# A change to a kernel

A Trainium2 kernel in raw Bass. Each change is traced through the code before it is run; then its result is given, and at the end why.

## The inputs

From the reference program:

~~~python
kernel_name = 'mk_early_fusion_d2_tok_img512_r4_1bf166'
~~~

The reference program's inputs, by name, type and shape:

~~~text
x: float32 [32, 3, 96, 96]
txt: float32 [32, 77, 128]
L0_tok_W_main: float32 [64, 768]
L0_tok_b_main: float32 [64]
L0_tok_W_sx: float32 [16, 768]
L0_tok_b_sx: float32 [16]
L0_tok_W_sy: float32 [16, 768]
L0_tok_b_sy: float32 [16]
L0_tok_ln_g: float32 [128]
L0_tok_ln_b: float32 [128]
L0_attn_qkv1_w: float32 [128, 384]
L0_attn_qkv2_w: float32 [128, 384]
L0_attn_proj_w: float32 [128, 128]
L0_attn_conv1_w: float32 [16, 6]
L0_attn_conv1_b: float32 [16]
L0_attn_conv2_w: float32 [4, 16]
L0_attn_conv2_b: float32 [4]
L0_attn_chain_logit: float32 []
L0_ffn_Wg: float32 [128, 8]
L0_ffn_W1: float32 [8, 128, 256]
L0_ffn_b1: float32 [8, 256]
L0_ffn_W2: float32 [8, 256, 128]
L0_ffn_b2: float32 [8, 128]
L1_attn_Wq: float32 [128, 128]
L1_attn_bq: float32 [128]
L1_attn_Wk: float32 [128, 128]
L1_attn_bk: float32 [128]
L1_attn_Wv: float32 [128, 128]
L1_attn_bv: float32 [128]
L1_attn_Wo: float32 [128, 128]
L1_attn_bo: float32 [128]
L1_attn_rel_k: float32 [137, 16]
L1_attn_rel_v: float32 [137, 16]
L1_ffn_router_w: float32 [128, 8]
L1_ffn_router_b: float32 [8]
L1_ffn_Wi: float32 [8, 128, 512]
L1_ffn_Wh: float32 [8, 128, 512]
L1_ffn_b: float32 [8, 512]
L1_ffn_Wo: float32 [8, 128, 128]
L1_ffn_bo: float32 [8, 128]
~~~

## The kernel

This version passes the check below. Parts that the changes do not touch are left out, as marked.

~~~python
from contextlib import ExitStack, contextmanager
import numpy as np
import concourse.bass as bass
from concourse import mybir
F32 = mybir.dt.float32
F16 = mybir.dt.float16
ALU = mybir.AluOpType
ACT = mybir.ActivationFunctionType
AX_X = mybir.AxisListType.X
B = 32
NT = 36
TX = 77
N = NT + TX
D = 128
H = 8
DK = D // H
LN_EPS = 1e-5
BANK = 512
HB = 4
class Steps:
    def __init__(self, engine, sem, loop=0, per=0):
        self.engine, self.sem, self.base, self.per, self.n = engine, sem, loop * per, per, 0
    def done(self, instruction):
        instruction.then_inc(self.sem, 1)
        self.n += 1
        self.engine.wait_ge(self.sem, self.base + self.n)
    def close(self):
        assert self.n == self.per, (self.n, self.per)
class Phase:
# ... lines 30 to 37 left out
    def sb(self, name, shape, dtype=F32):
        return self.ctx.enter_context(self.nc.sbuf_tensor(f"{self.name}_{name}", shape, dtype))
    def sem(self, name):
        self.sems.append(self.nc.alloc_semaphore(f"{self.name}_{name}"))
        return self.sems[-1]
# ... lines 43 to 52 left out
def ln_tiles(ph, tag, parts):
    return {n: ph.sb(f"{tag}_{n}", [parts, B, 6] if n == "stats" else [parts, B])
            for n in ("stats", "sum", "diff", "var", "std", "rstd", "offset")}
def ln_variance(dve, steps, t, images, var_ready):
    st = t["stats"][:, images]
    dve.tensor_tensor(t["sum"][:, images], st[:, :, 1], st[:, :, 4], ALU.add).then_inc(steps.sem, 1)
    dve.tensor_tensor(t["diff"][:, images], st[:, :, 1], st[:, :, 4], ALU.subtract).then_inc(steps.sem, 1)
    steps.n += 2
    steps.done(dve.tensor_tensor(t["var"][:, images], st[:, :, 2], st[:, :, 5], ALU.add))
    steps.done(dve.scalar_tensor_tensor(t["diff"][:, images], t["diff"][:, images], D / 4.0, t["diff"][:, images], ALU.mult, ALU.mult))
    dve.tensor_tensor(t["var"][:, images], t["diff"][:, images], t["var"][:, images], ALU.add).then_inc(var_ready, 1)
def ln_scale(dve, steps, t, images, scale_ready):
    steps.done(dve.reciprocal(t["rstd"][:, images], t["std"][:, images]))
    dve.scalar_tensor_tensor(t["offset"][:, images], t["sum"][:, images], -0.5, t["rstd"][:, images], ALU.mult, ALU.mult)\
       .then_inc(scale_ready, 1)
def scores_of(ps):
    return ps[0:N, :, 4 * N:4 * N + 32].rearrange("p k (i e) -> p k i e", e=8)
def norm_and_turn(nc, name, h, hT, ps, ident, eps, hn=None, gate=None, gate_in=None, gate_count=0):
    M, G, BY_ACT = 8, B // 8, 6
    BY_DVE = M - BY_ACT
    with Phase(nc, name) as ph:
        if hn is None:
            hn = ph.sb("hn", [N, B, D])
        t = ln_tiles(ph, "ln", N)
        names = "stats_done var_ready std_ready scale_ready dve_step by_act by_dve turned moved gated".split()
        s = {n: ph.sem(n) for n in names}
        def images(g):
            return slice(M * g, M * g + M)
        with ph.block() as block:
            @block.vector
            def _(dve):
# ... lines 84 to 87 left out
                def scale(g):
# ... lines 89 to 92 left out
                        dve.tensor_scalar(hn[:, b, :], h[:, b, :], t["rstd"][:, b:b + 1], t["offset"][:, b:b + 1],
                                          ALU.mult, ALU.add).then_inc(s["by_dve"], 1)
# ... lines 95 to 103 left out
            def _(pe):
# ... lines 105 to 112 left out
                for g in range(G):
                    for i in range(M):
# ... lines 115 to 119 left out
                        tr = pe.transpose(ps[:, b // 4, (b % 4) * N:(b % 4 + 1) * N], hn[:, b, :], ident[0:N, 0:N])
# ... lines 121 to 129 left out
            def _(act):
                def root(g):
                    act.wait_ge(s["var_ready"], g + 1)
                    act.activation(t["std"][:, images(g)], t["var"][:, images(g)], ACT.Sqrt, bias=eps[0:N], scale=1.0 / D)\
                       .then_inc(s["std_ready"], 1)
                root(0)
                for g in range(G):
                    act.wait_ge(s["scale_ready"], g + 1)
                    for b in range(M * g, M * g + BY_ACT):
                        act.activation(hn[:, b, :], h[:, b, :], ACT.Identity, bias=t["offset"][:, b:b + 1],
                                       scale=t["rstd"][:, b:b + 1]).then_inc(s["by_act"], 1)
# ... lines 141 to 147 left out
def front(nc, h, hT, ps, ident, eps, dram, next_loads, w_chain, next_in):
    CW, M, G, PARTS = 14, 8, B // 8, 4
    COLS = M * NT
    with Phase(nc, "front") as ph:
        sb = ph.sb
        xv, xh = sb("xv", [128, 3, B * 6, CW]), sb("xh", [128, 3, B, CW, 6])
        w_main, w_x, w_y = sb("w_main", [128, 2, 3, 64]), sb("w_x", [128, PARTS, 3, 32]), sb("w_y", [128, PARTS, 3, 32])
        bias, gain, shift = sb("bias", [D, 1]), sb("gain", [NT, D]), sb("shift", [NT, D])
        tokT, tok = sb("tokT", [D, 2, COLS]), sb("tok", [NT, 2, M, D])
        hn = sb("hn", [N, 2, M, D])
# ... lines 158 to 160 left out
        s = {n: ph.sem(n) for n in names}
        x_in = [ph.sem(f"x_in{g}") for g in range(G)]
        txt_in = [ph.sem(f"txt_in{g}") for g in range(G)]
        def images(g):
            return slice(M * g, M * g + M)
        with ph.block() as block:
            @block.sync
            def _(sp):
                sp.dma_start(w_x[:], dram["tok_w_x"]).then_inc(s["weights_in"], 16)
                for g in range(G):
                    rows = slice(6 * M * g, 6 * M * (g + 1))
                    sp.dma_start(xv[:, :, rows, :], dram["x_v"][:, :, rows, :]).then_inc(x_in[g], 16)
# ... lines 173 to 175 left out
                    sp.dma_start(xh[:, :, images(g)], dram["x_h"][:, :, images(g)]).then_inc(x_in[g], 16)
                    if g == 0:
                        sp.dma_start(bias[:], dram["tok_bias"]).then_inc(s["small_in"], 16)
                        sp.dma_start(gain[:], dram["tok_gain"].partition_broadcast(NT)).then_inc(s["small_in"], 16)
                        sp.dma_start(shift[:], dram["tok_shift"].partition_broadcast(NT)).then_inc(s["small_in"], 16)
                    sp.dma_start(h[NT:N, images(g), :], dram["txt"][images(g)].rearrange("b t d -> t b d")).then_inc(txt_in[g], 16)
# ... lines 182 to 185 left out
            def _(pe):
                def embed(g, steps):
                    for i in steps:
                        p, c = (1, 2, 0, 3)[i // 3], i % 3
                        rows = slice(6 * M * g, 6 * M * (g + 1))
# ... lines 191 to 201 left out
                def turn_tokens(g):
                    pe.wait_ge(s["tokT_ready"], g + 1)
                    after(pe, s["tok_normed"], M * (g - 1))
                    for i in range(M):
                        tr = pe.transpose(ps[0:NT, 2 + 2 * (g % 2) + i // 4, i % 4 * D:(i % 4 + 1) * D],
                                          tokT[:, g % 2, i * NT:(i + 1) * NT], ident[:])
                    tr.then_inc(s["tok_turned"], 1)
                def turn_rows(g):
                    for half in range(2):
                        after(pe, s["hT_ready"], 2 * (g - 1) + half + 1)
                        for i in range(4 * half, 4 * half + 4):
                            pe.wait_ge(s["row_normed"], M * g + i + 1)
                            tr = pe.transpose(ps[:, 6 + half, i % 4 * N:(i % 4 + 1) * N], hn[:, g % 2, i, :], ident[0:N, 0:N])
                        tr.then_inc(s["row_turned"], 1)
# ... lines 216 to 228 left out
            def _(act):
                def move_tokens(g):
                    act.wait_ge(s["tokens_made"], g + 1)
                    after(act, s["tok_turned"], g - 1)
                    act.activation(tokT[:, g % 2], ps[:, g % 2, 0:COLS], ACT.Identity, bias=bias[:]).then_inc(s["tokT_ready"], 1)
                def root(g, t, parts, var, std):
                    act.wait_ge(s[var], g + 1)
                    act.activation(t["std"][:, images(g)], t["var"][:, images(g)], ACT.Sqrt, bias=eps[0:parts], scale=1.0 / D)\
                       .then_inc(s[std], 1)
                def norm_tokens(g):
                    act.wait_ge(s["tok_scale"], g + 1)
                    after(act, s["h_ready"], g - 1)
                    for i in range(M):
                        b = M * g + i
                        act.activation(tok[:, g % 2, i, :], ps[0:NT, 2 + 2 * (g % 2) + i // 4, i % 4 * D:(i % 4 + 1) * D], ACT.Identity,
                                       bias=tok_ln["offset"][:, b:b + 1], scale=tok_ln["rstd"][:, b:b + 1]).then_inc(s["tok_normed"], 1)
                def norm_rows(g):
                    act.wait_ge(s["row_scale"], g + 1)
                    after(act, s["row_turned"], 2 * (g - 1))
                    for i in range(M):
                        b = M * g + i
                        act.activation(hn[:, g % 2, i, :], h[:, b, :], ACT.Identity, bias=row_ln["offset"][:, b:b + 1],
                                       scale=row_ln["rstd"][:, b:b + 1]).then_inc(s["row_normed"], 1)
                def move_rows(g):
                    for half in range(2):
                        act.wait_ge(s["row_turned"], 2 * g + half + 1)
                        b = M * g + 4 * half
                        act.activation(hT[:, b:b + 4, :], ps[:, 6 + half, 0:4 * N].rearrange("p (b n) -> p b n", n=N),
                                       ACT.Copy).then_inc(s["hT_ready"], 1)
# ... lines 258 to 276 left out
            def _(dve):
# ... lines 278 to 284 left out
                def row_stats(g, which):
                    for i in which:
                        dve.bn_stats(row_ln["stats"][:, M * g + i, :], h[:, M * g + i, :]).then_inc(s["row_stats"], 1)
# ... lines 288 to 291 left out
                def shifts(g):
                    dve.wait_ge(s["gained"], g + 1)
                    dve.tensor_tensor(h[0:NT, images(g), :], tok[:, g % 2], shift[:].unsqueeze(1).broadcast_to([NT, M, D]),
                                      ALU.add).then_inc(s["h_ready"], 1)
                dve.wait_ge(s["small_in"], 48)
                for g in range(G + 1):
                    if g < G:
                        tok_stats(g)
                        ln_variance(dve, tok_steps, tok_ln, images(g), s["tok_var"])
                    if g:
                        dve.wait_ge(s["h_ready"], g)
                        dve.wait_ge(txt_in[g - 1], 16)
                        row_stats(g - 1, range(0, 3))
                    if g < G:
                        dve.wait_ge(s["tok_std"], g + 1)
                        ln_scale(dve, tok_steps, tok_ln, images(g), s["tok_scale"])
                    if g:
                        row_stats(g - 1, range(3, M))
                        dve.wait_ge(s["row_stats"], M * g)
                        ln_variance(dve, row_steps, row_ln, images(g - 1), s["row_var"])
                    if g < G:
                        gains(g)
                    if g:
                        dve.wait_ge(s["row_std"], g)
# ... lines 316 to 322 stand in the diff
    UNITS, STEPS, PAIRS = 15, 8, 4
    HALF = HB * N
    PV, FIRST = N + DK, 6
    CA, CB, GA, X, Y = 0, 2, 4, 6, 7
    SCORED = (0, 2, 4, 6)
    maps = nc.dram_tensor("la_maps", (SAVED, N, C, W), F32, kind="Internal").ap()
    with Phase(nc, "la") as ph:
        sb = ph.sb
        w_m, w_n = sb("w_m", [D, 2, 128]), sb("w_n", [D, 2, 128])
        w_v, w_out = sb("w_v", [D, 2 * D]), sb("w_out", [D, D])
        which, half_mask = sb("which", [128, 2]), sb("half_mask", [128, 2])
        key_hot, w1_rows = sb("key_hot", [128, 4]), sb("w1_rows", [128, 16])
        g_hot, w2_rows = sb("g_hot", [128, 8]), sb("w2_rows", [128, 4])
# ... lines 336 to 350 stand in the diff
        hid, opened = sb("hid", [128, 4, 2, HALF]), sb("opened", [128, 2, 2, HALF])
        gate = sb("gate", [N, 4, W])
        diff, soft = sb("diff", [N, W]), sb("soft", [N, W])
        mix, ET = sb("mix", [N, 2, W]), sb("ET", [N, W])
        T, ych, yT = sb("T", [N, D]), sb("ych", [128, 4, N]), sb("yT", [128, N])
        top, total, inv = sb("top", [N, 2, H]), sb("total", [N, 2 * H]), sb("inv", [N, 2 * H])
        mix_top, mix_total, mix_inv = sb("mix_top", [N, H]), sb("mix_total", [N, H]), sb("mix_inv", [N, H])
        names = ("zeroed act_setup dve_setup qk_made qk_ready S_made half_made S_out ST_out top_ready shifted "
# ... lines 359 to 371 stand in the diff
            return slice(i * N, (i + 1) * N)
        def two(x):
            return x.rearrange("p (k c) -> p k c", k=2)
        def banks(bank, parts=N):
            return ps[0:parts, bank:bank + 2, 0:HALF]
        def by_head(x):
            return x.rearrange("p (h n) -> p h n", h=H)
# ... lines 379 to 384 left out
        def maps_of(n, g):
            return bass.AP(maps.tensor, (n % SAVED * N + g) * C * W, [[G * C * W, R], [W, 8], [1, W]])
        with ph.block() as block:
            @block.sync
            def _(sp):
                sp.wait_ge(s["zeroed"], 1)
                def maps_in(n, g):
                    at = G * n + g
                    if at >= RING:
                        sp.wait_ge(s["conv_made"], UNITS * ((at - RING) // G) + 2 * ((at - RING) % G) + 2)
                    sp.dma_start(pairs[:, at % RING, :], maps_of(n, g)).then_inc(ring[at % RING], 16)
                def last_row_in(n):
                    after(sp, s["conv_made"], UNITS * (n - 1))
# ... lines 398 to 451 left out
            def _(pool):
                pool.memset(left[:], 0.0).then_inc(s["zeroed"], 1)
                for p in PERIODS:
                    m, c, f, z = p - 1, p, p + 2, p + 3
                    if ok(f):
                        pool.wait_ge(s["inv_ready"], f + 1)
                        for i in range(2):
                            x = P[:, f % 2, i, :, 0:N]
                            pool.tensor_tensor(x, x, per_head(inv[:, i * H:(i + 1) * H]), ALU.mult).then_inc(s["P_ready"], 1)
                    if ok(c):
                        after(pool, s["soft_ready"], c)
                        pool.tensor_tensor(diff[:], S[:, c % 4, 1], S[:, c % 4, 0], ALU.subtract).then_inc(s["diff_ready"], 1)
# ... lines 464 to 473 left out
                    if ok(m):
                        pool.wait_ge(s["E_inv"], m + 1)
                        x = by_head(mix[:, m % 2])
                        pool.tensor_tensor(x, x, per_head(mix_inv[:]), ALU.mult).then_inc(s["E_ready"], 1)
            @block.tensor
            def _(pe):
                def conv(c, g):
# ... lines 481 to 485 left out
                    for i in range(4 if g < G else 1):
# ... lines 487 to 490 left out
                        elif i % 2 == 0 and g:
                            pe.wait_ge(s["hid_ready"], UNITS * c + u - 1)
                        rows = slice(32 * i, 32 * i + 32)
# ... lines 494 to 499 left out
                def gates(c, g):
# ... lines 501 to 505 left out
                    pe.wait_ge(s["hid_ready"], UNITS * c + (2 * g + 2 if g < G else UNITS))
# ... lines 507 to 510 left out
                def score(z, i, part):
# ... lines 512 to 522 left out
                    for t in range(2):
                        for bank in range(2):
                            j = 2 * part + bank
                            rows = slice(32 * j, 32 * j + 32)
# ... lines 527 to 530 left out
                def turn_softmax(f, i):
                    pe.wait_ge(s["P_ready"], 2 * f + i + 1)
                    after(pe, s["ln_ready"], 2 * f)
                    for hd in range(H):
                        tr = pe.transpose(ps[0:N, (CB, CA)[i] + hd // HB, col(hd % HB)], P[:, f % 2, i, hd, 0:N], ident[0:N, 0:N])
                    tr.then_inc(s["PT_made"], 1)
                def values(f):
                    pe.wait_ge(s["S_out"], 2 * min(f + 2, B))
                    pe.matmul(ps[0:N, X, 0:2 * D], hT[:, f, :], w_v[:], start=True, stop=True).then_inc(s["V_made"], 1)
# ... lines 540 to 545 left out
                def left_product(f):
# ... lines 547 to 554 left out
                    mm.then_inc(s["tail_made"], 1)
                def turn_mix(e):
                    pe.wait_ge(s["E_ready"], e + 1)
                    after(pe, s["opened_ready"], PAIRS * min(e + 3, B))
                    after(pe, s["qk_ready"], min(e + 6, B))
                    for hd in range(H):
                        tr = pe.transpose(ps[0:N, GA + hd // HB, col(hd % HB)], mix[:, e % 2, col(hd)], ident[0:N, 0:N])
                    tr.then_inc(s["ET_made"], 1)
# ... lines 563 to 568 left out
                def chain(b):
                    pe.wait_ge(s["tail_logged"], b + 1)
                    attend(X, T[:], PT[:, 0]).then_inc(s["chain_made"], 1)
                def base(e):
                    pe.wait_ge(s["ET_ready"], e + 1)
                    after(pe, s["added"], e)
                    after(pe, s["S_out"], 2 * min(e + 6, B))
                    attend(Y, V1[:, e % 5], ET[:]).then_inc(s["base_made"], 1)
                def project(b):
                    after(pe, s["ET_ready"], b - 5)
                    after(pe, s["opened_ready"], PAIRS * min(b - 3, B))
                    for side, w in enumerate((w_n, w_m)):
                        for t in range(2):
                            mm = pe.matmul(ps[:, GA, col(2 * side + t)], w[:, t, :], hT[:, b, :], start=True, stop=True)
                    mm.then_inc(s["qk_made"], 1)
# ... lines 584 to 589 stand in the diff
                    e, f = p - 2, p + 2
                    for g in range(STEPS):
                        if g == 0 and ok(p + 1):
# ... lines 593 to 602 left out
                    if ok(f):
                        turn_softmax(f, 0)
                        turn_softmax(f, 1)
                        values(f)
                        right_product(f)
                    if ok(e):
                        turn_mix(e)
                    if ok(f):
                        left_product(f)
                    if ok(e):
                        base(e)
                    if ok(p + 4):
# ... lines 615 to 620 stand in the diff
                    act.wait_ge(s["conv_made"], UNITS * c + u + 1)
                    if u >= 4:
                        act.wait_ge(s["gate_made"], STEPS * c + (u - 4) // 2 + 1)
# ... lines 624 to 626 left out
                    act.activation(hid[:, u % 4, 0:n], ps[:, bank:bank + n, 0:HALF], ACT.Gelu_apprx_tanh, bias=b1[:])\
                       .then_inc(s["hid_ready"], 1)
                def open_gates(c, pair):
                    act.wait_ge(s["gate_made"], STEPS * c + 2 * pair + 2)
                    after(act, gates_in[pair % 2], 64 * ((PAIRS * c + pair) // 2))
                    act.activation(opened[:, pair % 2], ps[:, GA:GA + 2, 0:HALF], ACT.Tanh, bias=b2[:], scale=0.5)\
                       .then_inc(s["opened_ready"], 1)
                def turned_scores(z, i):
# ... lines 635 to 637 left out
                    act.activation(as_scored(ST[:, i]), scored(), ACT.Copy).then_inc(s["ST_out"], 1)
                def turned_softmax(f):
                    act.wait_ge(s["PT_made"], 2 * f + 1)
                    after(act, s["chain_made"], f)
                    act.activation(two(PT[:, 0]), banks(CB), ACT.Copy).then_inc(s["PT1_out"], 1)
                def raise_mix(m):
                    act.wait_ge(s["mixed"], m + 1)
                    act.activation(mix[:, m % 2], mix[:, m % 2], ACT.Exp, scale=0.5).then_inc(s["E_raised"], 1)
# ... lines 646 to 649 left out
                def raise_difference(c):
                    act.wait_ge(s["abs_ready"], c + 1)
                    act.activation(soft[:], soft[:], ACT.Exp, scale=-1.0).then_inc(s["abs_raised"], 1)
                def softplus(c):
                    act.wait_ge(s["abs_raised"], c + 1)
                    act.activation(soft[:], soft[:], ACT.Ln, bias=one[0:N]).then_inc(s["soft_logged"], 1)
                def log_right(f):
                    act.wait_ge(s["prod_made"], 2 * f + 1)
                    act.activation(two(Cr[:, f % 3]), banks(CB), ACT.Ln, bias=tiny[0:N]).then_inc(s["ln_ready"], 1)
                def log_left(f):
# ... lines 660 to 662 left out
                    x = ps[0:N, CA:CA + 2, 0:3 * PV].rearrange("p k (h n) -> p k h n", n=PV)
                    act.activation(Cl[:, 0:FIRST * N].rearrange("p (k h n) -> p k h n", k=2, n=N), x[:, :, :, 0:N],
                                   ACT.Ln, bias=tiny[0:N]).then_inc(s["ln_ready"], 1)
                    act.wait_ge(s["T_ready"], 2 * f + 2)
# ... lines 667 to 672 stand in the diff
                for p in PERIODS:
                    m, f, z = p - 1, p + 2, p + 3
                    for u in range(UNITS):
# ... lines 676 to 679 left out
                        if ok(z) and u in (1, 5):
                            turned_scores(z, u // 5)
                    if ok(p):
# ... lines 683 to 689 stand in the diff
                        raise_scores(z)
                    if ok(p):
                        raise_difference(p)
                    if ok(f):
                        log_right(f)
                    if ok(f):
# ... lines 696 to 702 stand in the diff
                    dve.wait_ge(s["P_raised"], f + 1)
                    signal(dve, dve.tensor_reduce(total[:], P[:, f % 2].rearrange("p i h n -> p (i h) n")[:, :, 0:N], AX_X, ALU.add),
                           s["sum_step"], f + 1)
                    after(dve, s["P_ready"], 2 * f)
                    dve.reciprocal(inv[:], total[:]).then_inc(s["inv_ready"], 1)
                def chained(b):
# ... lines 709 to 711 left out
                    dve.scalar_tensor_tensor(y, ps[:, X, col(1)], half_mask[:, 1:2], y, ALU.mult, ALU.add).then_inc(s["ych_ready"], 1)
                def softplus(m):
                    dve.wait_ge(s["soft_logged"], m + 1)
                    dve.wait_ge(s["diff_ready"], m + 1)
                    dve.scalar_tensor_tensor(soft[:], diff[:], 0.0, soft[:], ALU.max, ALU.add).then_inc(s["soft_ready"], 1)
# ... lines 717 to 725 left out
                def mixing(m, i):
# ... lines 727 to 733 left out
                    elif i == 2:
                        dve.wait_ge(s["soft_ready"], m + 1)
# ... lines 736 to 758 left out
                def absolute(c):
                    dve.wait_ge(s["diff_ready"], c + 1)
                    dve.scalar_tensor_tensor(soft[:], diff[:], -1.0, diff[:], ALU.mult, ALU.max).then_inc(s["abs_ready"], 1)
                def turned_softmax(f):
                    dve.wait_ge(s["PT_made"], 2 * f + 2)
                    after(dve, s["chain_made"], f)
                    dve.tensor_copy(two(PT[:, 1]), banks(CA)).then_inc(s["PT2_out"], 1)
                def values(f):
# ... lines 767 to 769 left out
                    dve.tensor_copy(P[:, f % 2, 0, :, N:PV], ps[0:N, X, D:2 * D].rearrange("p (h d) -> p h d", d=DK)).then_inc(s["V_ready"], 1)
                def mix_total_of(m):
                    dve.wait_ge(s["E_raised"], m + 1)
                    signal(dve, dve.tensor_reduce(mix_total[:], by_head(mix[:, m % 2]), AX_X, ALU.add), s["E_step"], m + 1)
                    after(dve, s["E_ready"], m)
                    dve.reciprocal(mix_inv[:], mix_total[:]).then_inc(s["E_inv"], 1)
                def turned_mix(e):
                    dve.wait_ge(s["ET_made"], e + 1)
                    after(dve, s["base_made"], e)
                    dve.tensor_copy(two(ET[:]), banks(GA)).then_inc(s["ET_ready"], 1)
                def transported(f):
                    dve.wait_ge(s["prod_made"], 2 * f + 2)
                    after(dve, s["chain_made"], f)
                    dve.tensor_scalar(T[:, 0:FIRST * DK].rearrange("p (k h d) -> p k h d", k=2, d=DK),
                                      ps[0:N, CA:CA + 2, 0:3 * PV].rearrange("p k (h n) -> p k h n", n=PV)[:, :, :, N:PV],
                                      w_chain[:], None, ALU.mult).then_inc(s["T_ready"], 1)
                    dve.wait_ge(s["tail_made"], f + 1)
                    dve.tensor_scalar(T[:, FIRST * DK:D].rearrange("p (h d) -> p h d", d=DK),
                                      ps[0:N, X, 0:2 * PV].rearrange("p (h n) -> p h n", n=PV)[:, :, N:PV],
                                      w_chain[:], None, ALU.mult).then_inc(s["T_ready"], 1)
                def attended(e):
                    dve.wait_ge(s["base_made"], e + 1)
                    after(dve, s["out_made"], e)
                    dve.wait_ge(s["ych_ready"], e + 1)
# ... lines 794 to 799 left out
                    for i in range(2):
                        dve.tensor_scalar(q[:, i], ps[:, GA, 0:2 * N], which[:, i:i + 1], None, ALU.mult)
                    dve.tensor_copy(k[:], ps[:, GA, 2 * N:4 * N]).then_inc(s["qk_ready"], 1)
# ... lines 803 to 808 stand in the diff
                setup(2, dve.memset(tiny[:], 1e-6))
                dve.wait_ge(consts_in, ALL_IN)
                setup(3, dve.tensor_tensor(w1[:], key_hot[:].unsqueeze(2).broadcast_to([128, 4, 16]),
                                           w1_rows[:].unsqueeze(1).broadcast_to([128, 4, 16]), ALU.mult))
                setup(4, dve.tensor_tensor(w2[:], g_hot[:].rearrange("p (r k) -> p r k", k=2).unsqueeze(2).broadcast_to([128, 4, 4, 2]),
                                           w2_rows[:].unsqueeze(1).unsqueeze(3).broadcast_to([128, 4, 4, 2]), ALU.mult))
                setup(5, dve.tensor_scalar(b2[:], b2[:], 0.5, None, ALU.mult))
                dve.wait_ge(s["act_setup"], 1)
                setup(6, dve.tensor_scalar(w_chain[:], w_chain[:], 0.5, 0.5, ALU.mult, ALU.add))
                for p in PERIODS:
                    m, c, e, f, z = p - 1, p, p - 2, p + 2, p + 3
                    if ok(p + 1):
# ... lines 821 to 826 stand in the diff
                            mixing(m, i)
                    if ok(z):
                        straight_scores(z, 0)
                    if ok(m):
                        mix_sum(m)
                        mix_shift(m)
                    if ok(z):
# ... lines 834 to 839 stand in the diff
                    if ok(m):
                        mix_total_of(m)
                    if ok(e):
# ... lines 843 to 845 left out
                    if ok(e):
                        attended(e)
                    if ok(p + 4):
# ... lines 849 to 876 stand in the diff
        left, best = sb("left", [128, 2, N]), sb("best", [128, 2, 4, 8])
        above, equal, rank = sb("above", [128, 2, N]), sb("equal", [128, 2, N]), sb("rank", [128, 2, N])
        room, ones = sb("room", [128, 2]), sb("ones", [128, N])
# ... lines 880 to 884 left out
        names = ("shifted raised gate_ready rows_made chosen turned_back place_ready hot_ready weighted_ready "
                 "gathered chosen_x_ready turned back_ready hid_zero hid_made hid_ready out_made out_ready put_back added dve_step").split()
        s = {n: ph.sem(n) for n in names}
        wide = [N, B, E]
        def images(q):
            return slice(Q * q, Q * q + Q)
        with ph.block() as block:
            @block.tensor
            def _(pe):
                def gather(q):
                    pe.wait_ge(s["hot_ready"], q + 1)
                    after(pe, s["chosen_x_ready"], q)
                    for i in range(Q):
                        mm = pe.matmul(ps[:, i // 2, i % 2 * 256:(i % 2 + 1) * 256], hn[:, Q * q + i, :], hot[:, q % 2, :, i, :],
                                       start=True, stop=True)
                    mm.then_inc(s["gathered"], 1)
                def turn(q):
                    pe.wait_ge(s["weighted_ready"], q + 1)
                    after(pe, s["back_ready"], q)
                    for e in range(E):
                        tr = pe.transpose(ps[:, 2 + e // HB, e % HB * N:(e % HB + 1) * N],
                                          weighted[:, q % 2, e].rearrange("p i s -> p (i s)"), ident[0:N, 0:N])
                    tr.then_inc(s["turned"], 1)
# ... lines 908 to 915 left out
                def second(n):
                    pe.wait_ge(s["hid_ready"], 2 * n + 2)
# ... lines 918 to 936 left out
                pe.wait_ge(consts_in, 80)
                pe.wait_ge(s["gate_ready"], 1)
                for k in range(2):
                    tr = pe.transpose(ps[:, 1, k * N:(k + 1) * N], gate[:, k * HALF:(k + 1) * HALF, :].rearrange("p b e -> p (b e)"),
                                      ident[0:N, 0:N])
                tr.then_inc(s["rows_made"], 1)
                for k in range(2):
                    pe.wait_ge(s["chosen"], k + 1)
                    pe.transpose(ps[0:N, 6 + k, 0:128], rank[:, k, :], ident[:]).then_inc(s["turned_back"], 1)
# ... lines 946 to 962 left out
            def _(act):
# ... lines 964 to 968 left out
                def raise_hidden(n):
                    for c in range(2):
                        act.wait_ge(s["hid_made"], 2 * n + c + 1)
                        after(act, s["out_made"], n - 1)
                        act.activation(hid[:, n % 2, c, :, 0:TOP], ps[:, 4 + c, 0:HALF * TOP].rearrange("p (i s) -> p i s", s=TOP),
                                       ACT.Gelu, bias=b1[:, n % E, c:c + 1]).then_inc(s["hid_ready"], 1)
# ... lines 975 to 984 left out
            def _(dve):
# ... lines 986 to 1000 left out
                def take_result(n):
                    k, e = n // E, n % E
                    dve.wait_ge(s["out_made"], n + 1)
                    dve.tensor_tensor(result[:, GROUPS * k:GROUPS * (k + 1), e, :], ps[:, 6 + n % 2, :].rearrange("p (g d) -> p g d", d=D),
                                      b2[:, e, :].unsqueeze(1).broadcast_to([128, GROUPS, D]), ALU.add).then_inc(s["out_ready"], 1)
                def add(q):
# ... lines 1007 to 1009 left out
                    dve.tensor_tensor(part, ps[0:N, bank:bank + Q, 0:D], part, ALU.add).then_inc(s["added"], 1)
# ... lines 1011 to 1059 left out
def relative_attention(nc, h, hT, ps, ident, eps, dram):
    J = 2 * N - 1
    W = H * N
# ... lines 1063 to 1066 left out
    HALVES = ((0, 16), (16, G4))
    Q4 = 4
    SETS = 3
    with Phase(nc, "ra") as ph:
        sb = ph.sb
# ... lines 1072 to 1077 left out
        rows = [(b_v, "ra_b_v"), (b_out, "ra_b_out")]
        ALL_IN = 16 * (len(loads) + len(rows))
        consts_in = ph.sem("consts_in")
# ... lines 1081 to 1112 left out
        with ph.block() as block:
# ... lines 1114 to 1129 left out
            def _(pe):
                def project(c):
# ... lines 1132 to 1134 left out
                    bank, images = 3 * (c % 2), hT[:, Q4 * c:Q4 * c + Q4, :].rearrange("p b n -> p (b n)")
# ... lines 1136 to 1168 left out
                def turn(b):
# ... lines 1170 to 1172 left out
                    for hd in range(H):
                        part, bank, t = hd // 4, hd // 2 % 2, hd % 2
                        place_of = 4 * bank + 2 * part + t
                        tr = pe.transpose(ps[0:N, 6 + hd // HB, hd % HB * N:(hd % HB + 1) * N],
# ... lines 1177 to 1188 left out
                def place(c):
                    lo, hi = HALVES[c]
# ... lines 1191 to 1257 left out
            def far_values_out(v):
                n = len(range(2 * v, min(2 * v + 2, G4)))
                lo = 2 * v % 16
                return y2[:, lo:lo + n, :], ps[:, v % 4, 0:n * 256].rearrange("p (g x) -> p g x", g=n)
            def placed(c, r):
                lo, hi = HALVES[c]
# ... lines 1264 to 1266 left out
            def _(act):
# ... lines 1268 to 1278 left out
                for b in range(B):
# ... lines 1280 to 1284 left out
                    for place_of in range(H):
                        bank, at = place_of // HB, place_of % HB * N
                        a = act.activation(z[:, b % 4, place_of * N:(place_of + 1) * N],
                                           ps[0:N, 2 * (b % SETS) + bank, at:at + N], ACT.Exp,
                                           bias=top[:, b % 2, place_of:place_of + 1],
# ... lines 1290 to 1370 left out
def lstm_experts(nc, h, hT, ps, ident, eps, dram, out):
    E, K, T = 8, 2, B
    C = K * N
    P = E // 2
    NP = N + 1
    PASSES = ((0, 0), (0, 1), (1, 0))
    FIRST, SPREAD = 8, (2, 4, 5, 7)
    PARTS_OF = ((0, 2),) + tuple((lo, min(lo + 4, T)) for lo in range(2, T, 4))
# ... lines 1379 to 1381 left out
    with Phase(nc, "ls") as ph:
        sb = ph.sb
# ... lines 1384 to 1401 left out
        bias = sb("bias", [D, E, 4])
# ... lines 1403 to 1427 left out
        with ph.block() as block:
            @block.sync
            def _(sp):
                for tile, name in ((bias, "ls_bias"), (w_out, "ls_w_out"), (b_out, "ls_b_out")):
                    sp.dma_start(tile[:], dram[name]).then_inc(s["consts_in"], 16)
                def store(g):
                    ks, rows = (slice(1, 4), slice(128, 512)) if g else (slice(0, 1), slice(0, 128))
# ... lines 1435 to 1446 left out
                def weights(t):
                    k = t % 2
                    rows = slice(t * E * K, (t + 1) * E * K)
# ... lines 1450 to 1476 left out
            def _(pe):
# ... lines 1478 to 1484 left out
                def turn(g, at, m, made):
                    for i, k in enumerate(range(1, 4) if g else range(1)):
                        tr = pe.transpose(ps[:, 6, at + i * N:at + (i + 1) * N], m[:, rows_of(k)].rearrange("p t e k -> p (t e k)"),
# ... lines 1488 to 1544 left out
            def _(act):
# ... lines 1546 to 1558 left out
                def hT_high(c):
                    lo, hi = PARTS_OF[c]
# ... lines 1561 to 1618 left out
            def _(dve):
# ... lines 1620 to 1705 left out
                def hT_low(c):
                    lo, hi = PARTS_OF[c]
# ... lines 1708 to 1721 left out
                dve.tensor_copy(one_hot[:], ident[0:E * K, 0:E * K]).then_inc(s["hot_ready"], 1)
# ... lines 1723 to 1776 left out
def build(nc, dram, out):
    with ExitStack() as ctx:
        def sb(name, shape):
            return ctx.enter_context(nc.sbuf_tensor(name, shape, F32))
        h = sb("h", [N, B, D])
        hT = sb("hT", [D, B, N])
        ident = sb("ident", [128, 128])
        eps = sb("eps", [128, 1])
        ps = ctx.enter_context(nc.psum_tensor("ps", [128, 8, BANK], F32))
        const_in = ctx.enter_context(nc.semaphore("const_in"))
        eps_set = ctx.enter_context(nc.semaphore("eps_set"))
        with nc.Block() as block:
            @block.sync
            def _(sp):
                sp.dma_start(ident[:], dram["ident"]).then_inc(const_in, 16)
                sp.wait_ge(const_in, 16)
            @block.vector
# ... lines 1794 to 1801 stand in the diff
    P = {}
    x = a["x"]
    cells = x.reshape(B, 3, 6, 2, 8, 12, 8)
# ... lines 1805 to 1827 left out
    P["ident"] = np.eye(128, dtype=np.float32)
    q1, k1, v1 = np.split(a["L0_attn_qkv1_w"], 3, axis=1)
    q2, k2, v2 = np.split(a["L0_attn_qkv2_w"], 3, axis=1)
    stack = lambda *w: np.stack([m.reshape(D, 2, 4, DK) for m in w], axis=3).reshape(D, 2, 128)
# ... lines 1832 to 1883 left out
    dram = {k: nc.dram_tensor("in_" + k, v.shape, F32, kind="ExternalInput").ap() for k, v in arrays.items()}
# ... lines 1885 to 1888 left out
~~~

## The check

Each version is built for the chip and then run in the instruction-level simulator with its race detector on. The run must end, and the outputs must be finite and agree with the reference within bounds. A version can fail by a data race, a semaphore race, a deadlock, NaN or inf, wrong values, a read of memory that it has not written, or a refusal by the build. The simulator fills memory that was never written with NaN and refuses most reads of bytes that still belong to an earlier tile. The race detector takes semaphore waits and drains, with what follows from them, as order. Queue order serves between TensorE's matmuls and transposes, except in the row-tile case below; on another engine it does not order a compute instruction's write after an earlier compute instruction's read, whatever the distance. It also counts as data races, when nothing orders them, two engines on one PSUM bank and 32-partition quadrant, reads included; two matmuls from different row tiles of one tiling mode into one bank and quadrant; and two Pool instructions in which different Q7 cores both read or both write the same 16 partitions, the cores being counted from each operand's start partition. A wait on an engine's compute instruction covers its earlier compute instructions. Most reads of SBUF or PSUM bytes last written under another tensor's name are refused, padding included.

## Change 1, to the kernel above

~~~diff
--- before.py
+++ after.py
@@ -316,7 +316,7 @@
                         ln_scale(dve, row_steps, row_ln, images(g - 1), s["row_scale"])
                     if g < G:
                         shifts(g)
-def logic_attention(nc, h, hT, ps, ident, eps, dram):
+def logic_attention(nc, h, hT, ps, ident, eps, dram, room):
     W = H * N
     R, G, C = 16, 7, 6
     RING, SAVED = 8, 5
@@ -336,15 +336,17 @@
         b1, b2, w_chain = sb("b1", [128, 1]), sb("b2", [128, 1]), sb("w_chain", [N, 1])
         one, tiny = sb("one", [128, 1]), sb("tiny", [128, 1])
         w1, w2 = sb("w1", [128, 4, 16]), sb("w2", [128, 4, 4, 2])
+        w_gate = sb("w_gate", [D, 8])
         loads = [(w_m, "la_w_m"), (w_n, "la_w_n"), (w_v, "la_w_v"), (w_out, "la_w_out"), (which, "la_which"),
                  (half_mask, "ra_half_mask"), (key_hot, "la_key_hot"), (w1_rows, "la_w1_rows"), (g_hot, "la_g_hot"),
-                 (w2_rows, "la_w2_rows"), (b1, "la_b1"), (b2, "la_b2")]
+                 (w2_rows, "la_w2_rows"), (b1, "la_b1"), (b2, "la_b2"), (w_gate, "ec_w_gate")]
         ALL_IN = 16 * (len(loads) + 1)
         consts_in = ph.sem("consts_in")
         front(nc, h, hT, ps, ident, eps, dram, loads, w_chain, consts_in)
         q, k = sb("q", [128, 2, 2 * N]), sb("k", [128, 2 * N])
         V1 = sb("V1", [N, 5, D])
-        P, PT = sb("P", [N, 2, 2, H, PV]), sb("PT", [N, 2, W])
+        P, PT = room[:].rearrange("p (b i h n) -> p b i h n", b=2, i=2, h=H), sb("PT", [N, 2, W])
+        rows, ln = room[:, 0:B * D].rearrange("p (b d) -> p b d", b=B), ln_tiles(ph, "ln", N)
         S, ST = sb("S", [N, 4, 2, W]), sb("ST", [N, 2, W])
         Cr, Cl = sb("Cr", [N, 3, W]), sb("Cl", [N, W])
         pairs, left = sb("pairs", [128, RING, W]), sb("left", [32, 2, W])
@@ -359,13 +361,15 @@
                  "conv_made hid_ready gate_made opened_ready PT_made PT1_out PT2_out V_made V_ready prod_made tail_made ln_ready tail_logged "
                  "T_ready chain_made ych_step ych_ready ET_made ET_ready base_made y_step yT_ready out_made added "
                  "P_raised sum_step inv_ready P_ready mix_step gates_used two_terms mix_top_step mixed E_raised E_step "
-                 "E_inv E_ready diff_ready abs_ready abs_raised soft_logged soft_ready").split()
+                 "E_inv E_ready diff_ready abs_ready abs_raised soft_logged soft_ready "
+                 "row_stats row_var row_std row_scale rows_ready rows_turned rows_moved gated ln_step").split()
         s = {n: ph.sem(n) for n in names}
         ring = [ph.sem(f"ring{i}") for i in range(RING)]
         left_in = [ph.sem(f"left_in{i}") for i in range(2)]
         S_saved, ln_saved = ([ph.sem(f"{n}{i}") for i in range(2)] for n in ("S_saved", "ln_saved"))
         gates_in = [ph.sem(f"gates_in{i}") for i in range(2)]
         PERIODS = range(-4, B + 2)
+        EARLY = B - 4
         def ok(b):
             return 0 <= b < B
         def col(i):
@@ -584,6 +588,24 @@
                 def output(e):
                     pe.wait_ge(s["yT_ready"], e + 1)
                     pe.matmul(ps[0:N, Y, 256:256 + D], yT[:], w_out[:], start=True, stop=True).then_inc(s["out_made"], 1)
+                def turn_rows(k):
+                    pe.wait_ge(s["rows_ready"], k + 1)
+                    if k == 0:
+                        pe.wait_ge(s["hid_ready"], UNITS * B)
+                    elif k == 4:
+                        pe.wait_ge(s["ET_ready"], B)
+                    elif k == 6:
+                        pe.wait_ge(s["ych_ready"], B)
+                    elif k == 7:
+                        pe.wait_ge(s["added"], B)
+                    for i in range(4):
+                        tr = pe.transpose(ps[:, k, i * N:(i + 1) * N], rows[:, 4 * k + i, :], ident[0:N, 0:N])
+                    tr.then_inc(s["rows_turned"], 1)
+                def gate_rows(k):
+                    pe.wait_ge(s["rows_moved"], k + 1)
+                    for i in range(4):
+                        mm = pe.matmul(ps[0:N, k, 4 * N + 8 * i:4 * N + 8 * i + 8], hT[:, 4 * k + i, :], w_gate[:], start=True, stop=True)
+                    mm.then_inc(s["gated"], 1)
                 pe.wait_ge(consts_in, ALL_IN)
                 pe.wait_ge(s["dve_setup"], 6)
                 for p in PERIODS:
@@ -615,6 +637,17 @@
                         project(p + 4)
                     if ok(e):
                         output(e)
+                    if p == B:
+                        for four in range(4):
+                            turn_rows(four)
+                            if four >= 2:
+                                gate_rows(four - 2)
+                for four in range(4, 8):
+                    turn_rows(four)
+                    gate_rows(four - 2)
+                gate_rows(6)
+                gate_rows(7)
+                pe.wait_ge(s["gated"], 8)
             @block.scalar
             def _(act):
                 def units(c, u):
@@ -667,6 +700,22 @@
                     x = ps[0:N, X, 0:2 * PV].rearrange("p (h n) -> p h n", n=PV)
                     act.activation(Cl[:, FIRST * N:W].rearrange("p (h n) -> p h n", n=N), x[:, :, 0:N],
                                    ACT.Ln, bias=tiny[0:N]).then_inc(s["tail_logged"], 1)
+                def root(n, images):
+                    act.wait_ge(s["row_var"], n + 1)
+                    act.activation(ln["std"][:, images], ln["var"][:, images], ACT.Sqrt, bias=eps[0:N], scale=1.0 / D)\
+                       .then_inc(s["row_std"], 1)
+                def scale_rows(k):
+                    act.wait_ge(s["row_scale"], 1 if 4 * k < EARLY else 2)
+                    if k == 0:
+                        act.wait_ge(s["tail_made"], B)
+                    for b in range(4 * k, 4 * k + 4):
+                        a = act.activation(rows[:, b, :], h[:, b, :], ACT.Identity, bias=ln["offset"][:, b:b + 1],
+                                           scale=ln["rstd"][:, b:b + 1])
+                    a.then_inc(s["rows_ready"], 1)
+                def move_rows(k):
+                    act.wait_ge(s["rows_turned"], k + 1)
+                    act.activation(hT[:, 4 * k:4 * k + 4, :], ps[:, k, 0:4 * N].rearrange("p (b n) -> p b n", n=N),
+                                   ACT.Copy).then_inc(s["rows_moved"], 1)
                 act.wait_ge(consts_in, ALL_IN)
                 signal(act, act.activation(w_chain[:], w_chain[:], ACT.Tanh, scale=0.5), s["act_setup"], 1)
                 act.wait_ge(s["dve_setup"], 6)
@@ -683,7 +732,14 @@
                         open_gates(p, 3)
                     if ok(f):
                         turned_softmax(f)
-                    act.preload_act_table_set("natural_log_exp_and_others")
+                    if p == B:
+                        scale_rows(0)
+                        for k in range(4):
+                            if k < 3:
+                                scale_rows(k + 1)
+                            move_rows(k)
+                    if p <= B:
+                        act.preload_act_table_set("natural_log_exp_and_others")
                     if ok(m):
                         raise_mix(m)
                     if ok(z):
@@ -696,7 +752,18 @@
                         log_left(f)
                     if ok(p):
                         softplus(p)
-                    act.preload_act_table_set("gelu_apprx_tanh_and_others")
+                    if p < B - 1:
+                        act.preload_act_table_set("gelu_apprx_tanh_and_others")
+                    if p == B - 1:
+                        root(0, slice(0, EARLY))
+                for k in range(4, 7):
+                    scale_rows(k)
+                for k in range(4, 7):
+                    move_rows(k)
+                root(1, slice(EARLY, B))
+                scale_rows(7)
+                move_rows(7)
+                act.wait_ge(s["rows_moved"], 8)
             @block.vector
             def _(dve):
                 def sums(f):
@@ -803,6 +870,17 @@
                 def add_output(e):
                     dve.wait_ge(s["out_made"], e + 1)
                     dve.tensor_tensor(h[:, e, :], ps[0:N, Y, 256:256 + D], h[:, e, :], ALU.add).then_inc(s["added"], 1)
+                steps = Steps(dve, s["ln_step"])
+                def row_statistics(lo, hi):
+                    dve.wait_ge(s["added"], hi)
+                    for b in range(lo, hi):
+                        dve.bn_stats(ln["stats"][:, b, :], h[:, b, :]).then_inc(s["row_stats"], 1)
+                def row_variance(images):
+                    dve.wait_ge(s["row_stats"], images.stop)
+                    ln_variance(dve, steps, ln, images, s["row_var"])
+                def row_scale(n, images):
+                    dve.wait_ge(s["row_std"], n + 1)
+                    ln_scale(dve, steps, ln, images, s["row_scale"])
                 def setup(i, instruction):
                     signal(dve, instruction, s["dve_setup"], i)
                 setup(1, dve.memset(one[:], 1.0))
@@ -821,6 +899,8 @@
                         chained(p + 1)
                     if ok(f):
                         sums(f)
+                    if p == B:
+                        row_scale(0, slice(0, EARLY))
                     if ok(m):
                         softplus(m)
                         for i in range(1, 6):
@@ -834,6 +914,11 @@
                         straight_scores(z, 1)
                     if ok(c):
                         absolute(c)
+                    if p == B - 1:
+                        row_statistics(0, EARLY)
+                        row_variance(slice(0, EARLY))
+                    if p == B + 1:
+                        row_statistics(EARLY, B - 1)
                     if ok(f):
                         turned_softmax(f)
                         values(f)
@@ -849,28 +934,28 @@
                         projected(p + 4)
                     if ok(e):
                         add_output(e)
-def expert_choice(nc, h, hT, ps, ident, eps, dram):
+                row_statistics(B - 1, B)
+                row_variance(slice(EARLY, B))
+                row_scale(1, slice(EARLY, B))
+def expert_choice(nc, h, hT, ps, ident, dram, room):
     E, F, TOP, PLACES = 8, 256, 2 * N // 8, 32
     HALF, Q = B // 2, 4
     GROUPS = HALF // Q
     with Phase(nc, "ec") as ph:
         sb = ph.sb
-        hn = sb("hn", [N, B, D])
-        w_gate = sb("w_gate", [D, E])
+        hn = room[:, 0:B * D].rearrange("p (b d) -> p b d", b=B)
         w1, b1 = sb("w1", [D, E, F]), sb("b1", [128, E, 2])
         w2, b2 = sb("w2", [128, E, 2, D]), sb("b2", [128, E, D])
         place_no = sb("place_no", [N, PLACES])
-        consts_in, gate_in = ph.sem("consts_in"), ph.sem("gate_in")
+        consts_in = ph.sem("consts_in")
         with ph.block() as block:
             @block.sync
             def _(sp):
-                sp.dma_start(w_gate[:], dram["ec_w_gate"]).then_inc(gate_in, 16)
                 sp.dma_start(place_no[:], dram["ec_place_no"].partition_broadcast(N)).then_inc(consts_in, 16)
                 sp.dma_start(b1[:], dram["ec_b1"]).then_inc(consts_in, 16)
                 sp.dma_start(w1[:], dram["ec_w1"]).then_inc(consts_in, 16)
                 sp.dma_start(w2[:], dram["ec_w2"]).then_inc(consts_in, 16)
                 sp.dma_start(b2[:].rearrange("p e d -> p (e d)"), dram["ec_b2"].partition_broadcast(128)).then_inc(consts_in, 16)
-        norm_and_turn(nc, "ec_norm", h, hT, ps, ident, eps, hn, w_gate, gate_in, 16)
         gate, place = sb("gate", [N, B, E]), sb("place", [N, B, E])
         peak, total, inv = sb("peak", [N, B]), sb("total", [N, B]), sb("inv", [N, B])
         rows = sb("rows", [128, 2, N])
@@ -1794,8 +1879,9 @@
             def _(dve):
                 dve.memset(eps[:], LN_EPS).then_inc(eps_set, 1)
                 dve.wait_ge(eps_set, 1)
-        logic_attention(nc, h, hT, ps, ident, eps, dram)
-        expert_choice(nc, h, hT, ps, ident, eps, dram)
+        with nc.sbuf_tensor("weights_or_rows", [N, 4 * H * (N + DK)], F32) as room:
+            logic_attention(nc, h, hT, ps, ident, eps, dram, room)
+            expert_choice(nc, h, hT, ps, ident, dram, room)
         relative_attention(nc, h, hT, ps, ident, eps, dram)
         lstm_experts(nc, h, hT, ps, ident, eps, dram, out)
 def host_layout(a):
~~~

### Trace

**Step 1. The diff, hunk by hunk.**
- `logic_attention` takes `room`.
- `w_gate` [128, 8] joins `loads`. `P` becomes a view of `room`, and `rows` views `room[:, 0:4096]`. `ln_tiles(ph, "ln", N)` is new.
- There are nine new semaphores, and `EARLY` = 28.
- PE: `turn_rows(k)` writes bank k, columns 0:452, and `gate_rows(k)` writes bank k, columns 452:484. k = 0..3 is turned at p == 32, the rest after the loop.
- ACT: `root`, `scale_rows` and `move_rows`. k = 0..3 is scaled and moved inside p == 32, before `raise_mix(m)`. The table preloads become conditional.
- DVE: row statistics, variance and scale at p = 31, 32, 33 and after the loop.
- `expert_choice` reads `hn` from `room` and drops `norm_and_turn`, `w_gate` and `gate_in`.
- `build` allocates `weights_or_rows` [113, 4128] around both phases.

**Step 2. Does SBUF hold it?** The attention phase, in bytes per partition:
- `h` 16384, `hT` 14464, `ident` 512, `eps` 4 and `room` 16512 give 47876.
- Weights and small constants with `w_gate` add 4164, giving 52040.
- `q`, `k`, `V1` add 5272; `PT` 7232; the layer-norm tiles 1536: 66080.
- `S` 28928, `ST` 7232, `Cr` 10848, `Cl` 3616, `pairs` 28928, `left` 7232: 152864.
- `hid` 14464, `opened` 7232, `gate` 14464, `diff` and `soft` 7232, `mix` 7232, `ET` 3616: 207104.
- `T`, `ych`, `yT` 2772 and the head statistics 288: 210164.

The Trainium skill's SBUF page gives about 208 KiB usable, which is 212992. About 2.8 KB is left, more than rounding of the small tensors costs. In `front`, the added 16512 meets roughly 92 KB of its own tiles and fits easily.

**Step 3. Shapes and names.** 2·2·8·129 = 4128 matches `room`, and 32·128 = 4096 fits inside it. `P` and `rows` carry one tensor name, and so does `hn` later. `room, ones = sb("room", ...)` rebinds the parameter only after `hn` was taken. `rows = slice(...)` in `conv` and `score` is local to them.

**Step 4. Does `scale_rows` overwrite live `P`?** The last f is 31, in period 29. `scale_rows(0)` has `act.wait_ge(s["tail_made"], B)`, 32, reached by `left_product(31)`. Pool's multiply precedes it through `P_ready`. The DVE sum precedes Pool through `inv_ready`. The overwrite is ordered.

**Step 5. Are banks free for `turn_rows`?** For k = 0, `hid_ready` ≥ 480 covers ACT's reads. The DVE reads of CA ended with `T_ready`, for which ACT waited in `log_left`, and `tail_logged` precedes `chain`. Banks 4 and 5 wait for `ET_ready` 32, bank 6 for `ych_ready` 32, bank 7 for `added` 32. Period 33 writes only banks 4, 5 and 7 on PE, so banks 0 to 3 keep their contents. No conflict appears here.

**Step 6. Statistics in period 31.** DVE's `row_statistics(0, 28)` needs `added` ≥ 28, and `add_output` has run through e = 28 by period 30. `ln_variance` raises `row_var` to 1. ACT reaches `root(0)` at the end of its period 31, and nothing that DVE needs before the variance lies behind it. DVE's `row_scale(0)` in period 32 waits `row_std` ≥ 1, which that root supplies. ACT's `scale_rows(0)` then finds `row_scale` 1.

**Step 7. Can `move_rows(0)` inside ACT period 32 ever be released?** It waits `rows_turned` ≥ 1, from `turn_rows(0)` on PE. On PE that call stands under `if p == B:`, after `output(e)` of the same period, with e = 30. Before it in PE's queue come, in order:
- `turn_mix(30)`: `E_ready` ≥ 31, fed by ACT `raise_mix(30)` and DVE `mix_total_of(30)` in period 31. That is reachable.
- `base(30)`: `pe.wait_ge(s["ET_ready"], e + 1)`, so `ET_ready` ≥ 31.
- `output(30)`: `pe.wait_ge(s["yT_ready"], e + 1)`, so 31.

**Step 8. Who raises `ET_ready` to 31?** Only DVE's `turned_mix(30)` does. It cannot fire before `ET_made` 31, which is PE period 32. The DVE loop prints every line except three after `if ok(e):`, and those follow `mix_total_of(m)`. So `turned_mix(e)` stands behind `mix_total_of(m)` in the same period. Those three lines are left out, but every printed position before `mix_total_of` is taken by another call. As a second path independent of them, `attended(e)` is printed after `mix_total_of(m)` too. It waits `base_made` and feeds `output(30)`.

**Step 9. What does `mix_total_of(31)` wait for?** In DVE period 32, m = 31, and `dve.wait_ge(s["E_raised"], m + 1)` means 32. The only increment is in `raise_mix`, which runs once per m. The 32nd is `raise_mix(31)`, in ACT period 32, since m = p - 1. Its place in that period is after the added block:
- `scale_rows(0)`
- `scale_rows(1)`, `move_rows(0)`, and so on to `move_rows(3)`
- the preload
- `if ok(m): raise_mix(m)`

ACT therefore stands at `move_rows(0)` with `E_raised` at 31.

**Step 10. The circle with values.**
- ACT: `rows_turned` ≥ 1 while it is 0, before `raise_mix(31)`.
- DVE: `E_raised` ≥ 32 while it is 31, before `turned_mix(30)` and `attended(30)`.
- PE: `ET_ready` ≥ 31 while it is 30, in `base(30)`, before `turn_rows(0)`.

Could another engine break it? Pool's period 32 work, `E_ready` 32, itself needs `E_inv` 32 from DVE. SP raises none of the three. Before the change ACT had no wait on PE between its period start and `raise_mix(31)` in period 32, so this edge is new. It does not depend on timing, because each wait's only producer is queued behind the next blocked engine.

**Step 11. The remaining places.** After the loop, ACT's `scale_rows(4..6)`, `move_rows(4..6)`, then `root(1)` would be met by PE's `turn_rows(4..6)` and by DVE, whose last variance needs only `added`. PE's `turn_rows(7)` waits `rows_ready` 8, which follows `root(1)` and `row_scale` 2. `gate_rows(4)` and `gate_rows(5)` need `rows_moved` 5 and 6, given before `root(1)`. No circle exists there. `scores_of` reads columns 452:484, the same that `gate_rows` writes.

**Step 12. Weighing.** Space, aliasing and bank ordering close on quoted lines. One fault stands, certain on every schedule: in period 32 ACT, PE and DVE wait on each other in a ring. The forecast is a deadlock.

Verdict before the run: it deadlocks (chance of passing: 4 in 100).

### Result

The version deadlocked.

~~~text
DeadlockException: Deadlock detected!
simulate(): machine quiescent with 19 timeline(s) still parked — deadlock:
  core 0 I-10629: parked on SemWait { wait: SyncWait { sync_type: semaphore, id: 132, ant_name: Some("la_ET_ready"), wait_mode: sem_ge_imm, wait_value: Some(31), wait_reg: None }, receive_overhead_ns: 12 }
  core 0 I-13389: parked on SemWait { wait: SyncWait { sync_type: semaphore, id: 161, ant_name: Some("la_rows_turned"), wait_mode: sem_ge_imm, wait_value: Some(1), wait_reg: None }, receive_overhead_ns: 8 }
  core 0 I-15919: parked on SemWait { wait: SyncWait { sync_type: semaphore, id: 147, ant_name: Some("la_E_raised"), wait_mode: sem_ge_imm, wait_value: Some(32), wait_reg: None }, receive_overhead_ns: 7 }
[cut]
~~~

## Trying a fix

Step 10 found this ring: `la_ET_ready` 31 is PE's wait in `base(30)`, `la_rows_turned` 1 is ACT's in `move_rows(0)`, and `la_E_raised` 32 is DVE's in `mix_total_of(31)`; the other parked timelines are cut. `raise_mix(31)` has to precede ACT's row block.

~~~diff
--- before.py
+++ after.py
@@ -733,4 +733,8 @@
                     if ok(f):
                         turned_softmax(f)
+                    if p <= B:
+                        act.preload_act_table_set("natural_log_exp_and_others")
+                    if ok(m):
+                        raise_mix(m)
                     if p == B:
                         scale_rows(0)
@@ -739,8 +743,4 @@
                                 scale_rows(k + 1)
                             move_rows(k)
-                    if p <= B:
-                        act.preload_act_table_set("natural_log_exp_and_others")
-                    if ok(m):
-                        raise_mix(m)
                     if ok(z):
                         raise_scores(z)
~~~

`raise_mix(31)` needs only `mixed` 32, which DVE reaches without the new rows, so DVE can feed `base(30)` and `output(30)`, and PE then reaches `turn_rows(0)`. Waits, counts and space are unchanged. `scale_rows(k + 1)` still precedes `move_rows(k)`, as PE's order requires. The remaining risk is a race or wrong value that the deadlock hid in the later row turns, or in left-out lines; the printed waits appear to cover those. Chance of passing: 85 in 100.

The patched version passed the check.

The run confirms that raising the last mix before the rows breaks the ring, and that the row work behind it finishes with right values; the patched version was not run on a chip. It cures the fault with no wait changed. It gives up starting `scale_rows(0)` ahead of `raise_mix(31)`, which the ring did not demand: with PE's and DVE's order as it is, `raise_mix(31)` has to precede only `move_rows(0)`, not the whole row block, because the waits of `scale_rows`, `row_scale` 1 and `tail_made` 32, end without the raised mix. Nor does PE's order require `scale_rows(k + 1)` before `move_rows(k)`: `turn_rows(k)` waits for `rows_ready` k + 1, which `scale_rows(k)` gives. The forecast's claim that DVE reaches `mixed` 32 rests partly on left-out lines, which hold that increment.

## Why change 1 failed

The deciding rule comes from the code: a wait can end only if its sole producer does not lie, on an in-order queue, behind a wait that depends on it. Before the change, no printed wait on PE stood ahead of ACT's `raise_mix(31)` in period 32.

A chip would hang too (not run): the Trainium skill's page on debugging hangs names an unsatisfiable set of semaphore waits as a cause.

The trace in hindsight. The forecast was right, by the real cause: steps 7 to 10 decided it.

Step 8 rested on left-out lines for the place of `turned_mix(e)` and for the increment of `yT_ready` in `attended(e)`, and step 10's "ACT had no wait on PE" leaned partly on lines not printed. The reported waits settle that DVE stops in `mix_total_of(31)`, as step 9 said. The pass of the patched version supports steps 2 to 5 and 11 on space, aliasing, bank order and the tail after the loop, in the simulator only.

To carry over. When work on several engines is inserted into one period of a software pipeline, write out each engine's queue for that period and check that no new wait stands ahead of an increment which another engine needs to reach the new producer. Here, with PE's and DVE's order as it is, `raise_mix(31)` had to come before ACT's wait for the row turns, because PE reaches those turns only after work that the raised mix releases.
